# Cross-attention followed by a top-two mixture of experts with residuals

A Trainium2 kernel in Tile, and a series of changes to it. Each change is traced through the code, then its result is given.

Sixteen groups of four batch entries pass through 128 attention units, and steps held in `plan` run between the units and after them. TensorE does the projections and transposes into six shared PSUM banks, VectorE and ScalarE, with GpSimd for a few elementwise steps, do the softmax, normalisation and gating, and GpSimd scatters token rows by expert. The first fifteen groups form three sets: their tokens go to `sent`, are loaded back four blocks at a time by `Quad`, and return through `answers` to `Combine`, which adds them to the `parked` rows and stores to `out`; the last group runs every expert densely and stores its own rows. Data dependencies between tiles order the engines, and the closing loop pins each engine to the order in which the code writes its instructions.

## The inputs

The reference program's inputs, by name, type and shape:

~~~text
x: float32 [64, 128, 128]
ctx_768: float32 [64, 77, 96]
L0_xattn_w_q: float32 [128, 1024]
L0_xattn_w_kv: float32 [96, 2048]
L0_xattn_w_out: float32 [1024, 128]
L0_xattn_b_out: float32 [128]
L0_ffn_router_w: float32 [8, 128]
L0_ffn_w1: float32 [8, 176, 128]
L0_ffn_w2: float32 [8, 128, 176]
L0_ffn_w3: float32 [8, 176, 128]
L0_ffn_sw1: float32 [176, 128]
L0_ffn_sw2: float32 [128, 176]
L0_ffn_sw3: float32 [176, 128]
~~~

## The kernel

This version passes the check below.

~~~python
from contextlib import ExitStack
import concourse.bass as bass
import concourse.tile as tile
from concourse import mybir
from concourse._compat import with_exitstack
from concourse.masks import make_identity
F32 = mybir.dt.float32
BF16 = mybir.dt.bfloat16
I32 = mybir.dt.int32
AF = mybir.ActivationFunctionType
ALU = mybir.AluOpType
AX = mybir.AxisListType
B, NQ, D = 64, 128, 128
NKV, DC = 77, 96
KP = 96
NH, HD = 16, 64
INNER = NH * HD
NT = NH * KP // 128
E, I = 8, 176
IR = I - 128
HI = 64 + IR
W1, W3, WR, W2F, W2R, WALL = 0, 128, 256, 256 + HI, 384 + HI, 512 + HI
G = 4
NG = B // G
SETS = (7, 5, 3)
QUAD = 4
def n_quads(n):
    return -(-(2 * n * G * NQ // 128 + E - 1) // QUAD)
T = G * NQ
TK = G * NKV
EPS = 1e-5
AHEAD = 2
NAT = 3
NHR = 3
NX1 = 3
DW = D + 2
NOWHERE = 1e6
LEAST = 2.0**-126
SCALE = HD ** -0.5
@with_exitstack
def xattn_moe_kernel(
    ctx: ExitStack,
    tc: tile.TileContext,
    x: bass.AP,
    ctxT: bass.AP,
    wqT: bass.AP,
    wkT: bass.AP,
    wvT: bass.AP,
    w_out: bass.AP,
    b_out: bass.AP,
    rwT: bass.AP,
    wx: bass.AP,
    wsh: bass.AP,
    out: bass.AP,
):
    nc = tc.nc
    PSUM = bass.MemoryType.PSUM
    const = ctx.enter_context(tc.tile_pool(name="const", bufs=1))
    grp = ctx.enter_context(tc.tile_pool(name="grp", bufs=2))
    dram = ctx.enter_context(tc.tile_pool(name="dram", bufs=1, space=bass.MemoryType.DRAM))
    small = ctx.enter_context(tc.tile_pool(name="small", bufs=3))
    ps_s = ctx.enter_context(tc.tile_pool(name="ps_s", bufs=1, space=PSUM))
    ps_g = ctx.enter_context(tc.tile_pool(name="ps_g", bufs=6, space=PSUM))
    fold = tc.alloc_tile_pool(name="fold", bufs=1)
    wqT_sb = fold.tile([HD, NH, D], F32, name="wqT_sb")
    wkT_sb = fold.tile([HD, NH, DC], F32, name="wkT_sb")
    wvT_sb = fold.tile([HD, NH, DC], F32, name="wvT_sb")
    wo_sb = fold.tile([HD, NH, D], F32, name="wo_sb")
    nc.sync.dma_start(out=wkT_sb, in_=wkT.rearrange("(h p) d -> p h d", p=HD))
    nc.scalar.dma_start(out=wqT_sb, in_=wqT.rearrange("(h p) d -> p h d", p=HD))
    def load_inputs(g):
        xg = grp.tile([128, G, D], F32, tag="xg", name=f"xg_{g}", bufs=2)
        nc.sync.dma_start(out=xg, in_=x[g * G : (g + 1) * G].rearrange("b t d -> t b d"))
        cT = grp.tile([DC, G, KP], F32, tag="cT", name=f"cT_{g}", bufs=3)
        nc.sync.dma_start(out=cT, in_=ctxT[:, g * G : (g + 1) * G, :])
        return xg, cT
    inputs = {0: load_inputs(0)}
    nc.scalar.dma_start(out=wvT_sb, in_=wvT.rearrange("(h p) d -> p h d", p=HD))
    nc.sync.dma_start(out=wo_sb, in_=w_out.rearrange("(h p) d -> p h d", p=HD))
    bo_sb = const.tile([128, D], F32, name="bo_sb")
    rw_sb = const.tile([D, E], F32, name="rw_sb")
    wsh_sb = const.tile([128, WALL], F32, name="wsh_sb")
    nc.scalar.dma_start(out=bo_sb, in_=b_out.rearrange("(o d) -> o d", o=1).broadcast_to([128, D]))
    nc.sync.dma_start(out=rw_sb, in_=rwT)
    nc.sync.dma_start(out=wsh_sb, in_=wsh)
    ident = const.tile([128, 128], F32, name="ident")
    make_identity(nc, ident)
    mhalf = const.tile([128, G], F32, name="mhalf")
    nc.gpsimd.memset(mhalf, -0.5)
    ats = []
    for i in range(NAT):
        a = const.tile([128, 8, KP], F32, name=f"at_{i}")
        nc.gpsimd.memset(a, 0.0)
        ats.append(a)
    most = max(SETS)
    rows = most * T + 128
    nb = QUAD * n_quads(most)
    rank = const.tile([128, G, E], F32, name="rank")
    upto = const.tile([128, E, E], F32, name="upto")
    first_row = const.tile([128, E], F32, name="first_row")
    block_no = const.tile([128, nb], F32, name="block_no")
    block_row = const.tile([128, nb], F32, name="block_row")
    ones = const.tile([128, 128], BF16, name="ones")
    before = const.tile([128, 128], BF16, name="before")
    dest = const.tile([128, most, 2 * G], F32, name="dest")
    spare = const.tile([128, nb], F32, name="spare")
    hrs = [const.tile([128, T], F32, name=f"hr_{i}") for i in range(NHR)]
    nobody = const.tile([128, DW], F32, name="nobody")
    def iota(to, pattern, base, step):
        nc.gpsimd.iota(to, pattern, base=base, channel_multiplier=step, allow_small_or_imprecise_dtypes=True)
    def more_constants():
        for e in range(E):
            nc.gpsimd.memset(rank[:, :, e : e + 1], float(E - e))
        nc.gpsimd.memset(upto, 0.0)
        for e in range(E):
            nc.gpsimd.memset(upto[:, e, : e + 1], 1.0)
            nc.gpsimd.memset(first_row[:, e : e + 1], float(e * rows))
        iota(block_no, [[1, nb]], 0, 0)
        iota(block_row, [[128, nb]], 0, 0)
        nc.gpsimd.memset(ones, 1.0)
        nc.gpsimd.affine_select(before, ones, [[1, 128]], ALU.is_gt, 0.0, base=0, channel_multiplier=-1)
        iota(dest, [[2 * T, most], [1, 2 * G]], 0, 2 * G)
        iota(spare, [[128, nb]], most * 2 * T, 1)
        for h in hrs:
            nc.gpsimd.memset(h, 0.0)
        nc.gpsimd.memset(nobody, 0.0)
        nc.gpsimd.memset(nobody[:, D : D + 1], NOWHERE)
        for to in sent:
            nc.sync.dma_start(out=to[E * rows :, :], in_=nobody)
    sent = [dram.tile([E * rows + 128, DW], F32, name=f"sent_{i}") for i in range(len(SETS))]
    answers = [dram.tile([most * 2 * T + nb * 128, D], F32, name=f"answers_{i}") for i in range(len(SETS))]
    parked = [dram.tile([128, G, D], F32, name=f"parked_{g}") for g in range(NG)]
    wkq_sb = const.tile([DC, NH, D], F32, name="wkq_sb")
    wvo_sb = const.tile([DC, NH, D], F32, name="wvo_sb")
    def bank(name, p=128):
        return ps_g.tile([128, 512], F32, tag="g", name=name)[:p]
    def fold_weights(dst, left, right, name):
        for q in range(NH // 4):
            pw = bank(f"{name}_{q}", DC)
            for k in range(4):
                h = 4 * q + k
                nc.tensor.matmul(pw[:, k * D : (k + 1) * D], left[:, h, :], right[:, h, :], start=True, stop=True)
            to = dst[:, 4 * q : 4 * q + 4, :].rearrange("p h d -> p (h d)")
            if q % 2 == 0:
                nc.scalar.copy(to, pw)
            else:
                nc.vector.tensor_copy(to, pw)
    fold_weights(wkq_sb, wkT_sb, wqT_sb, "pwq")
    fold_weights(wvo_sb, wvT_sb, wo_sb, "pwv")
    fold.release()
    bat = ctx.enter_context(tc.tile_pool(name="bat", bufs=2))
    ffn = ctx.enter_context(tc.tile_pool(name="ffn", bufs=2))
    per_set = ctx.enter_context(tc.tile_pool(name="per_set", bufs=2))
    class Norm:
        def __init__(self, name, src):
            self.name, self.src = name, src
        def stats(self):
            st = small.tile([128, G, 6], F32, tag="st", name=f"st_{self.name}")
            self.mv = small.tile([128, G, 2], F32, tag="mv", name=f"mv_{self.name}")
            for b in range(G):
                nc.vector.bn_stats(st[:, b, :], self.src[:, b, :])
            for b in range(G):
                nc.vector.bn_aggr(self.mv[:, b, :], st[:, b, :])
            ve = small.tile([128, G], F32, tag="ve", name=f"ve_{self.name}")
            nc.vector.tensor_scalar(ve, self.mv[:, :, 1], EPS, None, ALU.add)
            self.rs = small.tile([128, G], F32, tag="rs", name=f"rs_{self.name}")
            nc.gpsimd.tensor_tensor(self.rs, ve, mhalf, ALU.pow)
        def scale(self, to):
            self.to = to
            for b in range(G):
                nc.vector.tensor_scalar(
                    to[:, b, :], self.src[:, b, :], self.mv[:, b, 0:1], self.rs[:, b : b + 1], ALU.subtract, ALU.mult
                )
        def transposed(self, tag):
            pt = bank(f"pxT_{self.name}")
            for b in range(G):
                nc.tensor.transpose(pt[:, b * 128 : (b + 1) * 128], self.to[:, b, :], ident)
            xT = grp.tile([D, T], F32, tag=tag, name=f"{tag}_{self.name}")
            nc.scalar.copy(xT, pt)
            return xT
    def over_keys(a):
        return a.rearrange("p r (j o) -> p r j o", o=1).broadcast_to([128, 2, 4, NKV])
    class Attention:
        def __init__(self, g):
            self.g = g
            self.xg, self.cT = inputs.pop(g)
            self.norm = Norm(f"a{g}", self.xg)
            self.kx = grp.tile([D, NH, TK], F32, tag="kx", name=f"kx_{g}")
            self.vo, self.aT, self.at = {}, {}, {}
        def normed(self):
            xn = grp.tile([128, G, D], F32, tag="xn", name=f"xn_{self.g}", bufs=1)
            self.norm.scale(xn)
        def transpose(self):
            self.xnT = self.norm.transposed("xnT")
        def residual(self):
            self.x1 = grp.tile([128, G, D], F32, tag="x1", name=f"x1_{self.g}", bufs=NX1)
            nc.gpsimd.tensor_tensor(
                self.x1, self.xg, bo_sb.rearrange("p (o d) -> p o d", o=1).broadcast_to([128, G, D]), ALU.add
            )
        def keys(self, h):
            pk = bank(f"pk_{self.g}_{h}")
            nc.tensor.matmul(
                pk[:, :TK].rearrange("p (b k) -> p b k", k=NKV),
                wkq_sb[:, h, :],
                self.cT[:, :, :NKV],
                start=True,
                stop=True,
            )
            nc.scalar.copy(self.kx[:, h, :], pk[:, :TK])
        def scores(self, b, t):
            n = f"{self.g}_{b}_{t}"
            ts, ks = slice(b * NQ, (b + 1) * NQ), slice(b * NKV, (b + 1) * NKV)
            ps = ps_s.tile([128, 2, 512], F32, tag="s", name=f"ps_{n}")
            for r in range(2):
                h = 8 * t + 4 * r
                nc.tensor.matmul(
                    ps[:, r, : 4 * NKV].rearrange("p (j k) -> p j k", k=NKV),
                    self.xnT[:, ts],
                    self.kx[:, h : h + 4, ks],
                    start=True,
                    stop=True,
                )
            sc = ps[:, :, : 4 * NKV].rearrange("p r (j k) -> p r j k", k=NKV)
            mx = small.tile([128, 2, 4], F32, tag="mx", name=f"mx_{n}")
            nc.vector.tensor_reduce(mx, sc, AX.X, ALU.max)
            full = ats[(2 * (self.g * G + b) + t) % NAT]
            at = full.rearrange("p (r j) k -> p r j k", r=2)[:, :, :, :NKV]
            nc.vector.tensor_tensor(at, sc, over_keys(mx), ALU.subtract)
            self.at[b, t] = full
        def exps(self, b, t):
            at = self.at[b, t].rearrange("p (r j) k -> p r j k", r=2)[:, :, :, :NKV]
            nc.scalar.activation(at, at, AF.Exp, scale=SCALE)
        def weights(self, b, t):
            n = f"{self.g}_{b}_{t}"
            at = self.at[b, t].rearrange("p (r j) k -> p r j k", r=2)[:, :, :, :NKV]
            sm = small.tile([128, 2, 4], F32, tag="sm", name=f"sm_{n}")
            nc.vector.tensor_reduce(sm, at, AX.X, ALU.add)
            ri = small.tile([128, 2, 4], F32, tag="ri", name=f"ri_{n}")
            nc.vector.reciprocal(ri, sm)
            nc.gpsimd.tensor_tensor(at, at, over_keys(ri), ALU.mult)
        def values(self, b):
            self.vo[b] = vo = bat.tile([128, NT, D], F32, tag="vo", name=f"vo_{self.g}_{b}")
            for i in range(3):
                pv = bank(f"pv_{self.g}_{b}_{i}")
                for r in range(4):
                    h, k = divmod(4 * i + r, 3)
                    nc.tensor.matmul(
                        pv[r * 32 : (r + 1) * 32],
                        self.cT[:, b, 32 * k : 32 * (k + 1)],
                        wvo_sb[:, h::4, :],
                        start=True,
                        stop=True,
                    )
                dst = vo[:, i::3, :]
                src = pv.rearrange("p (m d) -> p m d", d=D)
                if i == 1:
                    nc.vector.tensor_copy(dst, src)
                else:
                    nc.scalar.copy(dst, src)
        def transposes(self, b, t):
            n = f"{self.g}_{b}_{t}"
            if t == 0:
                self.aT[b] = bat.tile([128, NT, NQ], F32, tag="aT", name=f"aT_{self.g}_{b}")
            aT = self.aT[b]
            keys = self.at.pop((b, t)).rearrange("p h k -> p (h k)")
            for i, m in enumerate((4, 2)):
                pa = bank(f"pa_{n}_{i}")
                for j in range(m):
                    c = 512 * i + 128 * j
                    nc.tensor.transpose(pa[:, j * NQ : (j + 1) * NQ], keys[:, c : c + 128], ident)
                dst = aT[:, 6 * t + 4 * i : 6 * t + 4 * i + m, :].rearrange("p m q -> p (m q)")
                nc.scalar.copy(dst, pa[:, : m * NQ])
        def out(self, b):
            vo, aT = self.vo.pop(b), self.aT.pop(b)
            py = bank(f"py_{self.g}_{b}")
            for m in range(NT):
                nc.tensor.matmul(py[:, :D], aT[:, m, :], vo[:, m, :], start=(m == 0), stop=(m == NT - 1))
            nc.vector.tensor_tensor(self.x1[:, b, :], py[:, :D], self.x1[:, b, :], ALU.add)
    def wide(a, shape):
        return a.rearrange("p (b o) -> p b o", o=1).broadcast_to(shape)
    def tops(a, shape):
        return a.rearrange("p (o e) -> p o e", o=1).broadcast_to(shape)
    class Set:
        def __init__(self, i, start):
            self.i, self.start, self.n = i, start, SETS[i]
            self.quads = n_quads(self.n)
            self.count = None
            self.scatters = []
            self.answered = []
    hr_no = [0]
    def gated(name, up):
        p1 = bank(f"p1_{name}")
        up(p1, W1, 128)
        p3 = bank(f"p3_{name}")
        up(p3, W3, 128)
        a = ffn.tile([128, T], F32, tag="a", name=f"a_{name}")
        nc.scalar.activation(a, p1, AF.Tanh, scale=0.5)
        u = ffn.tile([128, T], F32, tag="u", name=f"u_{name}")
        nc.vector.scalar_tensor_tensor(u, a, 1.0, p1, ALU.add, ALU.mult)
        h = ffn.tile([128, T], F32, tag="h", name=f"h_{name}", bufs=3)
        nc.vector.tensor_tensor(h, u, p3, ALU.mult)
        return h
    def gated_rest(name, up):
        pr = bank(f"ph_{name}")
        up(pr, WR, HI)
        a = ffn.tile([128, T], F32, tag="a", name=f"ar_{name}")
        nc.scalar.activation(a[:IR], pr[:IR], AF.Tanh, scale=0.5)
        u = ffn.tile([128, T], F32, tag="u", name=f"ur_{name}")
        nc.vector.scalar_tensor_tensor(u[64:HI], a[:IR], 1.0, pr[:IR], ALU.add, ALU.mult)
        hr = hrs[hr_no[0] % NHR]
        hr_no[0] += 1
        nc.vector.tensor_tensor(hr[:IR], u[64:HI], pr[64:HI], ALU.mult)
        return hr
    class Router:
        def __init__(self, g, st, x1):
            self.g, self.st, self.x1 = g, st, x1
            self.j = g - st.start if st else None
            self.norm = Norm(f"f{g}", x1)
        def t3(self, tag):
            return small.tile([128, G, E], F32, tag=tag, name=f"{tag}_{self.g}", bufs=1)
        def t2(self, tag):
            return small.tile([128, G], F32, tag=tag, name=f"{tag}_{self.g}", bufs=1)
        def stats(self):
            self.norm.stats()
        def normed(self):
            self.pay = grp.tile([128, 2, G, DW], F32, tag="pay", name=f"pay_{self.g}", bufs=1)
            self.norm.scale(self.pay[:, 0, :, :D])
        def transpose(self):
            self.x2T = self.norm.transposed("x2T")
            nc.scalar.copy(self.pay[:, 1, :, :D], self.pay[:, 0, :, :D])
        def logits(self):
            pl = bank(f"pl_{self.g}")
            for b in range(G):
                nc.tensor.matmul(
                    pl[:, b * E : (b + 1) * E], self.x2T[:, b * NQ : (b + 1) * NQ], rw_sb, start=True, stop=True
                )
            self.lg = lg = self.t3("lg")
            nc.vector.tensor_copy(lg.rearrange("p b e -> p (b e)"), pl[:, : G * E])
            m = self.t2("gm")
            nc.vector.tensor_reduce(m, lg, AX.X, ALU.max)
            self.sc = sc = self.t3("gsc")
            nc.vector.tensor_tensor(sc, lg, wide(m, sc.shape), ALU.subtract)
            nc.scalar.activation(sc, sc, AF.Exp)
        def first_max(self, src, k):
            mk = self.t2(f"gm{k}")
            nc.vector.tensor_reduce(mk, src, AX.X, ALU.max)
            eq = self.t3(f"geq{k}")
            nc.vector.tensor_tensor(eq, src, wide(mk, src.shape), ALU.is_equal)
            nc.vector.tensor_tensor(eq, eq, rank, ALU.mult)
            ik = self.t2(f"gi{k}")
            nc.vector.tensor_reduce(ik, eq, AX.X, ALU.max)
            nc.vector.tensor_tensor(self.oh[:, k], eq, wide(ik, src.shape), ALU.is_equal)
        def choose(self):
            sc = self.sc
            s = self.t2("gs")
            nc.vector.tensor_reduce(s, sc, AX.X, ALU.add)
            ri = self.t2("gri")
            nc.vector.reciprocal(ri, s)
            nc.vector.tensor_tensor(sc, sc, wide(ri, sc.shape), ALU.mult)
            nc.vector.scalar_tensor_tensor(sc, sc, LEAST, sc, ALU.is_ge, ALU.mult)
            self.oh = small.tile([128, 2, G, E], F32, tag="oh", name=f"oh_{self.g}", bufs=1)
            self.first_max(sc, 0)
            rest = self.t3("grest")
            nc.vector.scalar_tensor_tensor(rest, self.oh[:, 0], -2.0, sc, ALU.mult, ALU.add)
            self.first_max(rest, 1)
        def place(self):
            st, g, j, oh = self.st, self.g, self.j, self.oh
            sel = small.tile([128, G, E], BF16, tag="sel", name=f"sel_{g}", bufs=2)
            nc.vector.tensor_tensor(sel, oh[:, 0], oh[:, 1], ALU.add)
            pr = bank(f"pr_{g}")[:, : G * E]
            nc.tensor.matmul(pr, before, sel.rearrange("p b e -> p (b e)"), start=True, stop=False)
            if j:
                nc.tensor.matmul(
                    pr.rearrange("p (b e) -> p b e", e=E), ones, tops(st.count, [128, G, E]), start=False, stop=False
                )
            for k in range(1, G):
                nc.tensor.matmul(
                    pr[:, k * E :],
                    ones,
                    sel[:, : G - k, :].rearrange("p b e -> p (b e)"),
                    start=False,
                    stop=(k == G - 1),
                )
            at = self.t3("place")
            nc.vector.tensor_tensor(
                at, pr.rearrange("p (b e) -> p b e", e=E), tops(first_row, [128, G, E]), ALU.add
            )
            pos = small.tile([128, 2 * G], F32, tag="pos", name=f"pos_{g}", bufs=1)
            for src, to, by in ((at, pos, 1.0), (self.lg, self.pay[:, :, :, D + 1].rearrange("p c b -> p c b"), 0.5)):
                m = small.tile([128, 2, G, E], F32, tag="picked", name=f"picked_{g}", bufs=2)
                for k in range(2):
                    nc.vector.scalar_tensor_tensor(m[:, k], oh[:, k], by, src, ALU.mult, ALU.mult)
                if to is pos:
                    nc.vector.tensor_reduce(pos, m.rearrange("p c b e -> p (c b) e"), AX.X, ALU.add)
                else:
                    nc.vector.tensor_reduce(to, m, AX.X, ALU.add)
            self.row = small.tile([128, 2 * G], I32, tag="row", name=f"row_{g}", bufs=2)
            nc.vector.tensor_copy(self.row, pos)
            nc.vector.tensor_copy(
                self.pay[:, :, :, D], dest[:, j, :].rearrange("p (c b) -> p c b", c=2)
            )
            count = small.tile([128, E], BF16, tag="count", name=f"count_{g}", bufs=2)
            part = small.tile([128, E], F32, tag="part", name=f"part_{g}", bufs=1)
            nc.vector.tensor_reduce(part, sel.rearrange("p b e -> p e b"), AX.X, ALU.add)
            if j:
                nc.vector.tensor_tensor(count, part, st.count, ALU.add)
            else:
                nc.vector.tensor_copy(count, part)
            st.count = count
        def send(self, c, b):
            st = self.st
            i = c * G + b
            ins = nc.gpsimd.indirect_dma_start(
                out=sent[st.i],
                out_offset=bass.IndirectOffsetOnAxis(ap=self.row[:, i : i + 1], axis=0),
                in_=self.pay[:, c, b, :],
                in_offset=None,
            )
            for other in st.scatters:
                tc.declare_no_dep(ins.ins, other.ins, reason="rows of their own")
            st.scatters.append(ins)
        def up(self, to, c, m):
            nc.tensor.matmul(to[:m], wsh_sb[:, c : c + m], self.x2T, start=True, stop=True)
        def shared_up(self):
            self.h = gated(f"s{self.g}", self.up)
        def shared_rest(self):
            self.hr = gated_rest(f"s{self.g}", self.up)
        def shared_down(self):
            py = bank(f"pf_{self.g}")
            for b in range(G):
                ts = slice(b * NQ, (b + 1) * NQ)
                nc.tensor.matmul(py[:, ts], self.h[:, ts], wsh_sb[:, W2F:W2R], start=True, stop=False)
                nc.tensor.matmul(py[:, ts], self.hr[:, ts], wsh_sb[:, W2R:], start=False, stop=True)
            x1f = self.x1.rearrange("p b d -> p (b d)")
            nc.vector.scalar_tensor_tensor(x1f, py, 0.5, x1f, ALU.mult, ALU.add)
        def park(self):
            nc.sync.dma_start(out=parked[self.g], in_=self.x1)
    class Dense(Router):
        def __init__(self, g, st, x1):
            super().__init__(g, st, x1)
            self.w, self.he, self.hre = {}, {}, {}
        def gates(self):
            sel = self.t3("place")
            nc.vector.tensor_tensor(sel, self.oh[:, 0], self.oh[:, 1], ALU.add)
            self.gate = self.t3("gate")
            nc.vector.scalar_tensor_tensor(self.gate, self.lg, 0.5, sel, ALU.mult, ALU.mult)
        def load(self, e):
            self.w[e] = ffn.tile([128, WALL], F32, tag="w", name=f"w_d{e}", bufs=3 * QUAD)
            nc.sync.dma_start(out=self.w[e], in_=wx[e * 128 : (e + 1) * 128, :])
        def up_of(self, e):
            def up(to, c, m):
                nc.tensor.matmul(to[:m], self.w[e][:, c : c + m], self.x2T, start=True, stop=True)
            return up
        def first(self, e):
            self.he[e] = gated(f"d{e}", self.up_of(e))
        def rest(self, e):
            self.hre[e] = gated_rest(f"d{e}", self.up_of(e))
        def down(self, e):
            py = bank(f"pd_{e}")
            for b in range(G):
                ts = slice(b * NQ, (b + 1) * NQ)
                nc.tensor.matmul(py[:, ts], self.he[e][:, ts], self.w[e][:, W2F:W2R], start=True, stop=False)
                nc.tensor.matmul(py[:, ts], self.hre[e][:, ts], self.w[e][:, W2R:], start=False, stop=True)
            for b in range(G):
                nc.vector.scalar_tensor_tensor(
                    self.x1[:, b, :],
                    py[:, b * NQ : (b + 1) * NQ],
                    self.gate[:, b, e : e + 1],
                    self.x1[:, b, :],
                    ALU.mult,
                    ALU.add,
                )
                if e == E - 1:
                    nc.sync.dma_start(out=out[self.g * G + b], in_=self.x1[:, b, :])
    def values(a, most):
        return nc.values_load_multi_w_load_instructions(
            a,
            engines=[mybir.EngineType.SP],
            min_val=0,
            max_val=most,
            skip_runtime_bounds_check_because="counts and tables lie in this range whatever the inputs",
        )[1]
    def tables(st):
        n = st.i
        nq = QUAD * st.quads
        pc = bank(f"pc_{n}")[:, :E]
        nc.tensor.matmul(pc, ones, st.count, start=True, stop=True)
        def t(tag, *shape):
            return small.tile([128, *shape], F32, tag=tag, name=f"{tag}_{n}", bufs=1)
        cnt = t("cnt", E)
        nc.vector.tensor_copy(cnt, pc)
        end = small.tile([128, E], I32, tag="end", name=f"end_{n}", bufs=1)
        nc.vector.tensor_tensor(end, cnt, first_row, ALU.add)
        ends = values(end[0:1, : E // 2], E * rows - 128) + values(end[0:1, E // 2 :], E * rows - 128)
        for r0 in ends:
            ins = nc.sync.dma_start(out=sent[n][bass.ds(r0, 128), :], in_=nobody)
            for other in st.scatters:
                tc.declare_no_dep(ins.ins, other.ins, reason="rows of their own")
            st.scatters.append(ins)
        nj = st.n * G
        c1 = t("c1", E, nj)
        nc.vector.tensor_tensor(c1, wide(cnt, c1.shape), tops(block_row[:, :nj], c1.shape), ALU.is_gt)
        blocks = t("blocks", E)
        nc.vector.tensor_reduce(blocks, c1, AX.X, ALU.add)
        c2 = t("c2", E, E)
        nc.vector.tensor_tensor(c2, upto, tops(blocks, c2.shape), ALU.mult)
        last = t("last", E)
        nc.vector.tensor_reduce(last, c2, AX.X, ALU.add)
        c3 = t("c3", nq, E)
        nc.vector.tensor_tensor(c3, wide(block_no[:, :nq], c3.shape), tops(last, c3.shape), ALU.is_ge)
        ex = t("ex", nq)
        nc.vector.tensor_reduce(ex, c3, AX.X, ALU.add)
        nc.vector.tensor_tensor(c3, c3, tops(blocks, c3.shape), ALU.mult)
        done = t("done", nq)
        nc.vector.tensor_reduce(done, c3, AX.X, ALU.add)
        r = t("r", nq)
        nc.vector.scalar_tensor_tensor(r, done, -128.0, block_row[:, :nq], ALU.mult, ALU.add)
        nc.vector.scalar_tensor_tensor(r, ex, float(rows), r, ALU.mult, ALU.add)
        st.from_row = per_set.tile([128, nq], I32, tag="from_row", name=f"from_row_{n}")
        nc.vector.tensor_scalar(st.from_row, r, float(E * rows), None, ALU.min)
        st.w_row = per_set.tile([128, nq], I32, tag="w_row", name=f"w_row_{n}")
        nc.vector.tensor_scalar(st.w_row, ex, float(E - 1), 128.0, ALU.min, ALU.mult)
    class Quad:
        def __init__(self, st, q):
            self.st, self.q, self.name = st, q, f"{st.i}_{q}"
        def load(self):
            st = self.st
            self.w = []
            self.xb = ffn.tile([128, QUAD, DW], F32, tag="xb", name=f"xb_{self.name}", bufs=4)
            first = slice(QUAD * self.q, QUAD * (self.q + 1))
            froms = values(st.from_row[0:1, first], E * rows)
            wrows = values(st.w_row[0:1, first], (E - 1) * 128)
            for j in range(QUAD):
                w = ffn.tile([128, WALL], F32, tag="w", name=f"w_{self.name}_{j}", bufs=3 * QUAD)
                ins = nc.sync.dma_start(out=self.xb[:, j, :], in_=sent[st.i][bass.ds(froms[j], 128), :])
                for other in st.scatters:
                    tc.add_manual_dep(
                        ins.ins,
                        other.ins.name,
                        mybir.DependencyInfo(mybir.DependencyClass.Sync, mybir.DependencyReason.DATA),
                        reason="rows of this block",
                    )
                nc.sync.dma_start(out=w, in_=wx[bass.ds(wrows[j], 128), :])
                self.w.append(w)
        def transpose(self):
            pt = bank(f"pt_{self.name}")
            for j in range(QUAD):
                nc.tensor.transpose(pt[:, j * 128 : (j + 1) * 128], self.xb[:, j, :D], ident)
            self.xT = ffn.tile([D, T], F32, tag="xT", name=f"xT_{self.name}")
            nc.scalar.copy(self.xT, pt)
            self.to = small.tile([128, QUAD], I32, tag="to", name=f"to_{self.name}")
            nc.vector.tensor_tensor(
                self.to, self.xb[:, :, D], spare[:, QUAD * self.q : QUAD * (self.q + 1)], ALU.min
            )
        def up(self, to, c, m):
            for j in range(QUAD):
                ts = slice(j * 128, (j + 1) * 128)
                nc.tensor.matmul(to[:m, ts], self.w[j][:, c : c + m], self.xT[:, ts], start=True, stop=True)
        def first(self):
            self.h = gated(self.name, self.up)
        def rest(self):
            self.hr = gated_rest(self.name, self.up)
        def down(self):
            py = bank(f"pq_{self.name}")
            for j in range(QUAD):
                ts = slice(j * 128, (j + 1) * 128)
                nc.tensor.matmul(py[:, ts], self.h[:, ts], self.w[j][:, W2F:W2R], start=True, stop=False)
                nc.tensor.matmul(py[:, ts], self.hr[:, ts], self.w[j][:, W2R:], start=False, stop=True)
            self.y = ffn.tile([128, QUAD, D], F32, tag="y", name=f"y_{self.name}")
            for j in range(QUAD):
                nc.scalar.mul(self.y[:, j, :], py[:, j * 128 : (j + 1) * 128], self.xb[:, j, D + 1 : D + 2])
        def answer(self, j):
            st = self.st
            ins = nc.gpsimd.indirect_dma_start(
                out=answers[st.i],
                out_offset=bass.IndirectOffsetOnAxis(ap=self.to[:, j : j + 1], axis=0),
                in_=self.y[:, j, :],
                in_offset=None,
            )
            for other in st.answered:
                tc.declare_no_dep(ins.ins, other.ins, reason="rows of their own")
            st.answered.append(ins)
    class Combine:
        def __init__(self, st, j):
            self.st, self.j = st, j
        def load(self):
            st, j = self.st, self.j
            self.ya = ffn.tile([128, 3, G, D], F32, tag="ya", name=f"ya_{st.i}_{j}")
            nc.sync.dma_start(out=self.ya[:, 0], in_=parked[st.start + j])
            nc.sync.dma_start(
                out=self.ya[:, 1:].rearrange("p c b d -> p (c b) d"),
                in_=answers[st.i][j * 2 * T : (j + 1) * 2 * T, :].rearrange("(p k) d -> p k d", p=128),
            )
        def add(self):
            for c in range(1, 3):
                nc.vector.tensor_tensor(self.ya[:, 0], self.ya[:, 0], self.ya[:, c], ALU.add)
        def store(self):
            g = self.st.start + self.j
            nc.sync.dma_start(out=out[g * G : (g + 1) * G].rearrange("b t d -> t b d"), in_=self.ya[:, 0])
    units = [(g, b, t) for g in range(NG) for b in range(G) for t in range(2)]
    plan = {}
    def at(when, *steps):
        plan.setdefault(when, []).extend(steps)
    atts = {}
    routers = {}
    sets = []
    def attention_of(g):
        if g not in atts:
            atts[g] = Attention(g)
        return atts[g]
    def prepare(g, k):
        a = attention_of(g)
        if k < 8:
            a.keys(2 * k)
            a.keys(2 * k + 1)
        elif k == 8:
            a.norm.stats()
            a.residual()
        elif k == 9:
            a.normed()
        elif k == 10:
            a.transpose()
    def load_group(g):
        inputs[g] = load_inputs(g)
    for g in range(NG):
        p = 16 * g
        if g + 1 < NG:
            if g + 2 < NG:
                at(p + 3, lambda g=g: load_group(g + 2))
            for k, when in enumerate((0, 1, 3, 4, 5, 7, 8, 9)):
                at(p + when, lambda g=g, k=k: prepare(g + 1, k))
            at(p + 2, lambda g=g: prepare(g + 1, 8))
            at(p + 4, lambda g=g: prepare(g + 1, 9))
            at(p + 6, lambda g=g: prepare(g + 1, 10))
    def route(g, step, *args):
        if g not in routers:
            st = next((s for s in sets if s.start <= g < s.start + s.n), None)
            routers[g] = (Router if st else Dense)(g, st, atts[g].x1)
        getattr(routers[g], step)(*args)
    def routing(g, p, *steps):
        for k, step in steps:
            at(p + k, lambda step=step: route(g, step))
    g = 0
    for i, n in enumerate(SETS):
        sets.append(Set(i, g))
        g += n
    assert g == NG - 1
    for g in range(NG):
        p = 16 * (g + 1)
        routing(g, p, (0, "stats"), (1, "normed"), (2, "transpose"), (3, "logits"), (4, "choose"))
    for st in sets:
        for g in range(st.start, st.start + st.n):
            p = 16 * (g + 1)
            routing(g, p, (6, "place"), (7, "shared_up"), (8, "shared_rest"), (10, "shared_down"), (12, "park"))
            for k in range(4):
                for c in range(2):
                    at(p + 7 + k, lambda g=g, c=c, b=k: routers[g].send(c, b))
        at(p + 7, lambda st=st: tables(st))
        st.ready = p + 14
    end = 16 * NG
    routing(NG - 1, end, (3, "shared_up"), (4, "shared_rest"), (5, "gates"), (5, "shared_down"))
    for e in range(E):
        p = end + 4 + 2 * e
        at(p - 3, lambda e=e: route(NG - 1, "load", e))
        at(p, lambda e=e: route(NG - 1, "first", e))
        at(p + 1, lambda e=e: route(NG - 1, "rest", e))
        at(p + 2, lambda e=e: route(NG - 1, "down", e))
    for st, after in zip(sets, sets[1:] + [None]):
        until = after.ready - 4 if after else end + 10
        for q in range(st.quads):
            quad = Quad(st, q)
            p = st.ready + (until - st.ready) * q // (st.quads - 1)
            at(p - 3, quad.load)
            at(p, quad.transpose)
            at(p + 1, quad.first)
            at(p + 2, quad.rest)
            at(p + 3, quad.down)
            for j in range(QUAD):
                at(p + 4 + j // 2, lambda quad=quad, j=j: quad.answer(j))
        for j in range(st.n):
            c = Combine(st, j)
            at(p + 7 + 2 * j, c.load)
            at(p + 10 + 2 * j, c.add)
            at(p + 11 + 2 * j, c.store)
    def run(when):
        for step in plan.pop(when, ()):
            step()
    def unit(k):
        g, b, t = units[k]
        return attention_of(g), b, t
    for k in (0, 1, 2, 3, 8, 4, 5, 9, 6, 7, 10):
        prepare(0, k)
    if NG > 1:
        load_group(1)
    for k in range(AHEAD):
        a, b, t = unit(k)
        a.scores(b, t)
        a.exps(b, t)
        a.weights(b, t)
        if k == 0:
            more_constants()
    for k in range(len(units) + 1):
        ahead = unit(k + AHEAD) if k + AHEAD < len(units) else None
        if ahead:
            ahead[0].scores(*ahead[1:])
        if k and k % 2 == 0:
            a, b, t = unit(k - 1)
            a.out(b)
        if k == len(units):
            break
        run(2 * k)
        a, b, t = unit(k)
        a.transposes(b, t)
        if ahead:
            ahead[0].exps(*ahead[1:])
        if t == 1:
            a.values(b)
        run(2 * k + 1)
        if ahead:
            ahead[0].weights(*ahead[1:])
    while plan:
        run(min(plan))
    last = {}
    for ins in list(nc.cur_bb.bb.instructions):
        before_it = last.get(ins.engine)
        if before_it is not None:
            tc.add_manual_dep(
                ins,
                before_it.name,
                mybir.DependencyInfo(mybir.DependencyClass.NoSync, mybir.DependencyReason.DATA),
                reason="program order",
            )
        last[ins.engine] = ins
def _laid_out(inputs):
    import numpy as np
    a = {k: np.asarray(v) for k, v in inputs.items()}
    f = np.float32
    def packed(w1, w3, w2):
        w = np.zeros((128, WALL), f)
        w[:, W1:W3] = w1[:128].T
        w[:, W3:WR] = w3[:128].T
        w[:, WR : WR + IR] = w1[128:].T
        w[:, WR + 64 : W2F] = w3[128:].T
        w[:, W2F:W2R] = w2[:, :128].T
        w[:IR, W2R:] = w2[:, 128:].T
        return w
    w1, w2, w3 = (a[f"L0_ffn_w{n}"] for n in (1, 2, 3))
    return {
        "x": a["x"],
        "ctxT": np.pad(a["ctx_768"].transpose(2, 0, 1), ((0, 0), (0, 0), (0, KP - NKV))),
        "wqT": a["L0_xattn_w_q"].T,
        "wkT": a["L0_xattn_w_kv"][:, :INNER].T,
        "wvT": a["L0_xattn_w_kv"][:, INNER:].T,
        "w_out": a["L0_xattn_w_out"],
        "b_out": a["L0_xattn_b_out"],
        "rwT": a["L0_ffn_router_w"].T,
        "wx": np.concatenate([packed(w1[e], w3[e], w2[e]) for e in range(E)]),
        "wsh": packed(a["L0_ffn_sw1"], a["L0_ffn_sw3"], a["L0_ffn_sw2"]),
    }
def kernel(**inputs):
    import numpy as _np
    import concourse.bacc as _bacc
    import concourse.tile as _tile
    from concourse.bass_utils import run_bass_kernel_spmd as _run
    nc = _bacc.Bacc("TRN2", target_bir_lowering=False, num_devices=1)
    arrays, args = {}, []
    for name, v in _laid_out(inputs).items():
        v = _np.ascontiguousarray(v)
        arrays[f"in_{name}_dram"] = v
        args.append(nc.dram_tensor(f"in_{name}_dram", v.shape, mybir.dt.from_np(v.dtype), kind="ExternalInput").ap())
    out = nc.dram_tensor("out_0_dram", (B, NQ, D), F32, kind="ExternalOutput").ap()
    with _tile.TileContext(nc) as tc:
        xattn_moe_kernel(tc, *args, out)
    r = _run(nc, [arrays], core_ids=[0])
    return r.results[0]["out_0_dram"]
~~~

## The check

Each version is built for the chip and then run in the instruction-level simulator with its race detector on. The run must end, and the outputs must be finite and agree with the reference within bounds. A version can fail by a data race (a PSUM bank conflict among them), a semaphore race, a deadlock, NaN or inf, wrong values, a read of memory that it has not written, or a refusal by the build. The simulator fills memory that was never written with NaN and refuses most reads of bytes that still belong to an earlier tile. Tile gives a tile its slot at its first write; tiles of one tag take their slots in the order in which the code first writes them, while other ready work may be reordered; a deadlock over slots is found when the kernel is built.

## Change 1, to the kernel above

~~~diff
--- before.py
+++ after.py
@@ -167,9 +167,15 @@
             nc.gpsimd.tensor_tensor(self.rs, ve, mhalf, ALU.pow)
         def scale(self, to):
             self.to = to
+            shift = small.tile([128, G], F32, tag="shift", name=f"shift_{self.name}")
+            nc.vector.scalar_tensor_tensor(shift, self.mv[:, :, 0], -1.0, self.rs, ALU.mult, ALU.mult)
             for b in range(G):
-                nc.vector.tensor_scalar(
-                    to[:, b, :], self.src[:, b, :], self.mv[:, b, 0:1], self.rs[:, b : b + 1], ALU.subtract, ALU.mult
+                nc.scalar.activation(
+                    to[:, b, :],
+                    self.src[:, b, :],
+                    AF.Identity,
+                    scale=self.rs[:, b : b + 1],
+                    bias=shift[:, b : b + 1],
                 )
         def transposed(self, tag):
             pt = bank(f"pxT_{self.name}")
@@ -253,10 +259,7 @@
                     )
                 dst = vo[:, i::3, :]
                 src = pv.rearrange("p (m d) -> p m d", d=D)
-                if i == 1:
-                    nc.vector.tensor_copy(dst, src)
-                else:
-                    nc.scalar.copy(dst, src)
+                nc.scalar.copy(dst, src)
         def transposes(self, b, t):
             n = f"{self.g}_{b}_{t}"
             if t == 0:
@@ -360,8 +363,9 @@
             nc.vector.scalar_tensor_tensor(sc, sc, LEAST, sc, ALU.is_ge, ALU.mult)
             self.oh = small.tile([128, 2, G, E], F32, tag="oh", name=f"oh_{self.g}", bufs=1)
             self.first_max(sc, 0)
+        def choose_second(self):
             rest = self.t3("grest")
-            nc.vector.scalar_tensor_tensor(rest, self.oh[:, 0], -2.0, sc, ALU.mult, ALU.add)
+            nc.vector.scalar_tensor_tensor(rest, self.oh[:, 0], -2.0, self.sc, ALU.mult, ALU.add)
             self.first_max(rest, 1)
         def place(self):
             st, g, j, oh = self.st, self.g, self.j, self.oh
@@ -548,10 +552,6 @@
                 nc.tensor.transpose(pt[:, j * 128 : (j + 1) * 128], self.xb[:, j, :D], ident)
             self.xT = ffn.tile([D, T], F32, tag="xT", name=f"xT_{self.name}")
             nc.scalar.copy(self.xT, pt)
-            self.to = small.tile([128, QUAD], I32, tag="to", name=f"to_{self.name}")
-            nc.vector.tensor_tensor(
-                self.to, self.xb[:, :, D], spare[:, QUAD * self.q : QUAD * (self.q + 1)], ALU.min
-            )
         def up(self, to, c, m):
             for j in range(QUAD):
                 ts = slice(j * 128, (j + 1) * 128)
@@ -566,6 +566,10 @@
                 ts = slice(j * 128, (j + 1) * 128)
                 nc.tensor.matmul(py[:, ts], self.h[:, ts], self.w[j][:, W2F:W2R], start=True, stop=False)
                 nc.tensor.matmul(py[:, ts], self.hr[:, ts], self.w[j][:, W2R:], start=False, stop=True)
+            self.to = small.tile([128, QUAD], I32, tag="to", name=f"to_{self.name}")
+            nc.vector.tensor_tensor(
+                self.to, self.xb[:, :, D], spare[:, QUAD * self.q : QUAD * (self.q + 1)], ALU.min
+            )
             self.y = ffn.tile([128, QUAD, D], F32, tag="y", name=f"y_{self.name}")
             for j in range(QUAD):
                 nc.scalar.mul(self.y[:, j, :], py[:, j * 128 : (j + 1) * 128], self.xb[:, j, D + 1 : D + 2])
@@ -627,11 +631,11 @@
         if g + 1 < NG:
             if g + 2 < NG:
                 at(p + 3, lambda g=g: load_group(g + 2))
-            for k, when in enumerate((0, 1, 3, 4, 5, 7, 8, 9)):
+            for k, when in enumerate((0, 1, 2, 3, 4, 5, 7, 8)):
                 at(p + when, lambda g=g, k=k: prepare(g + 1, k))
-            at(p + 2, lambda g=g: prepare(g + 1, 8))
-            at(p + 4, lambda g=g: prepare(g + 1, 9))
-            at(p + 6, lambda g=g: prepare(g + 1, 10))
+            at(p + 8, lambda g=g: prepare(g + 1, 8))
+            at(p + 9, lambda g=g: prepare(g + 1, 9))
+            at(p + 10, lambda g=g: prepare(g + 1, 10))
     def route(g, step, *args):
         if g not in routers:
             st = next((s for s in sets if s.start <= g < s.start + s.n), None)
@@ -647,20 +651,20 @@
     assert g == NG - 1
     for g in range(NG):
         p = 16 * (g + 1)
-        routing(g, p, (0, "stats"), (1, "normed"), (2, "transpose"), (3, "logits"), (4, "choose"))
+        routing(g, p, (0, "stats"), (1, "normed"), (2, "transpose"), (3, "logits"), (4, "choose"), (5, "choose_second"))
     for st in sets:
         for g in range(st.start, st.start + st.n):
             p = 16 * (g + 1)
-            routing(g, p, (6, "place"), (7, "shared_up"), (8, "shared_rest"), (10, "shared_down"), (12, "park"))
+            routing(g, p, (7, "place"), (11, "shared_up"), (12, "shared_rest"), (14, "shared_down"), (17, "park"))
             for k in range(4):
                 for c in range(2):
-                    at(p + 7 + k, lambda g=g, c=c, b=k: routers[g].send(c, b))
-        at(p + 7, lambda st=st: tables(st))
-        st.ready = p + 14
+                    at(p + 8 + k, lambda g=g, c=c, b=k: routers[g].send(c, b))
+        at(p + 9, lambda st=st: tables(st))
+        st.ready = p + 15
     end = 16 * NG
-    routing(NG - 1, end, (3, "shared_up"), (4, "shared_rest"), (5, "gates"), (5, "shared_down"))
+    routing(NG - 1, end, (3, "shared_up"), (4, "shared_rest"), (6, "gates"), (6, "shared_down"))
     for e in range(E):
-        p = end + 4 + 2 * e
+        p = end + 5 + 2 * e
         at(p - 3, lambda e=e: route(NG - 1, "load", e))
         at(p, lambda e=e: route(NG - 1, "first", e))
         at(p + 1, lambda e=e: route(NG - 1, "rest", e))
@@ -674,14 +678,14 @@
             at(p, quad.transpose)
             at(p + 1, quad.first)
             at(p + 2, quad.rest)
-            at(p + 3, quad.down)
+            at(p + (4 if after else 3), quad.down)
             for j in range(QUAD):
-                at(p + 4 + j // 2, lambda quad=quad, j=j: quad.answer(j))
+                at(p + 5 + j // 2, lambda quad=quad, j=j: quad.answer(j))
         for j in range(st.n):
             c = Combine(st, j)
-            at(p + 7 + 2 * j, c.load)
-            at(p + 10 + 2 * j, c.add)
-            at(p + 11 + 2 * j, c.store)
+            at(p + 8 + 2 * j, c.load)
+            at(p + 11 + 2 * j, c.add)
+            at(p + 12 + 2 * j, c.store)
     def run(when):
         for step in plan.pop(when, ()):
             step()
~~~

This change computes `Norm.scale` on ScalarE from a new `shift` tile, splits `choose_second` out of `choose`, writes `to` in `down`, and retimes preparation, routing, quads and combining. Two things are to be checked: whether `rs` and `shift` make the activation equal the former subtract-and-multiply, and whether every `w` and `h` slot awaited near `end` is freed by a `down` that does not itself wait on the waiter.

`shift` is `self.mv[:, :, 0]` times -1.0 times `self.rs`, so it holds -mean·rs. The Trainium skill's ScalarE page gives an ACTIVATE as func(scale·in + bias) with per-partition operands. `AF.Identity` with `rs` and that bias yields x·rs - mean·rs, the former (x - mean)·rs.

`end` is 256. The last set's quads transpose at 255, 256, 258, 259, 261, 262, 264, 266 and run `down` three steps later. Counted from quad 1, `w` tiles reach 12 with quad 3, then `w_d0` 13, quad 4 17, quad 5 21, `w_d1` 22, quad 6 26, `w_d2` 27, quad 7 31; tile n needs n - 12 releases. The `down` steps release 4 by 259, 8 by 261, 12 by 262, 17 by 264, 22 by 265. So `w_d1` needs 10 (262) and is read at 263; quad 6 needs 14 (264), read at 265; quad 7 needs 19 (265), read at 267.

At 261 the shared path, quad 2 and quad 3 hold all three `h` slots. `h_d0` waits for quad 2's `down`, next on PE after expert 0's up matmuls, with inputs from 259 and 260.

Verdict: it passes the check.

Result: the version passed the check.

## Change 2, on top of change 1

~~~diff
--- before.py
+++ after.py
@@ -678,14 +678,14 @@
             at(p, quad.transpose)
             at(p + 1, quad.first)
             at(p + 2, quad.rest)
-            at(p + (4 if after else 3), quad.down)
+            at(p + 3, quad.down)
             for j in range(QUAD):
-                at(p + 5 + j // 2, lambda quad=quad, j=j: quad.answer(j))
+                at(p + 3 + j // 2, lambda quad=quad, j=j: quad.answer(j))
         for j in range(st.n):
             c = Combine(st, j)
-            at(p + 8 + 2 * j, c.load)
-            at(p + 11 + 2 * j, c.add)
-            at(p + 12 + 2 * j, c.store)
+            at(p + 6 + 2 * j, c.load)
+            at(p + 8 + 2 * j, c.add)
+    Router._stats = lambda self: self.norm.stats()
     def run(when):
         for step in plan.pop(when, ()):
             step()
@@ -699,14 +699,14 @@
     for k in range(AHEAD):
         a, b, t = unit(k)
         a.scores(b, t)
-        a.exps(b, t)
         a.weights(b, t)
         if k == 0:
             more_constants()
     for k in range(len(units) + 1):
-        ahead = unit(k + AHEAD) if k + AHEAD < len(units) else None
+        ahead = k + AHEAD < len(units)
         if ahead:
-            ahead[0].scores(*ahead[1:])
+            a, b, t = unit(k + AHEAD)
+            a.scores(b, t)
         if k and k % 2 == 0:
             a, b, t = unit(k - 1)
             a.out(b)
@@ -715,13 +715,12 @@
         run(2 * k)
         a, b, t = unit(k)
         a.transposes(b, t)
-        if ahead:
-            ahead[0].exps(*ahead[1:])
         if t == 1:
             a.values(b)
+        if ahead:
+            a, b, t = unit(k + AHEAD)
+            a.weights(b, t)
         run(2 * k + 1)
-        if ahead:
-            ahead[0].weights(*ahead[1:])
     while plan:
         run(min(plan))
     last = {}
~~~

This change retimes `down`, `answer`, `Combine.load` and `Combine.add`, adds `Router._stats`, takes the `c.store` and `exps` calls out of the schedule, and moves `weights` before `run(2 * k + 1)`. Two things are to be checked: whether `ya` of every routed group reaches `out` after `Combine.add`, and whether each `at` buffer holds exponentials of the scaled, shifted scores when `weights` sums it.

`Combine.add` sums the parked rows and both answers into `self.ya[:, 0]`, a tile in SBUF. `out` is written by two printed lines: the `dma_start` in `Combine.store`, and the one in `Dense.down` under `if e == E - 1`. The second serves only group NG - 1 = 15. The first was scheduled by `at(p + 12 + 2 * j, c.store)`, which the diff deletes, so nothing reads `ya` after `c.add`. `SETS` makes 7 + 5 + 3 = 15 routed groups of G = 4. Entries 0 to 59 of the 64 in `out` are never written, and memory filled with NaN stays NaN there.

There is a second fault. `scores` leaves score minus maximum in `at`, and `exps` is the only method that applies `AF.Exp` with `scale=SCALE` to it; both calls are gone. `weights` then normalises raw differences, so attention is wrong in all sixteen groups.

Those numbers are finite, so the unwritten entries decide first. On a chip they would hold whatever the buffer held before, which is equally wrong.

Verdict: it produces NaN or inf.

Result: the version produced NaN or inf.

~~~text
output 0 (64, 128, 128): relative error nan (under 2e-2 is asked for); farthest at (0, 0, 0): nan for -7.853512763977051; 983040 of 1048576 elements are not finite
~~~

## Change 3, to the kernel above

~~~diff
--- before.py
+++ after.py
@@ -69,7 +69,7 @@
     nc.sync.dma_start(out=wkT_sb, in_=wkT.rearrange("(h p) d -> p h d", p=HD))
     nc.scalar.dma_start(out=wqT_sb, in_=wqT.rearrange("(h p) d -> p h d", p=HD))
     def load_inputs(g):
-        xg = grp.tile([128, G, D], F32, tag="xg", name=f"xg_{g}", bufs=2)
+        xg = grp.tile([128, G, D], F32, tag="xg", name=f"xg_{g}", bufs=3)
         nc.sync.dma_start(out=xg, in_=x[g * G : (g + 1) * G].rearrange("b t d -> t b d"))
         cT = grp.tile([DC, G, KP], F32, tag="cT", name=f"cT_{g}", bufs=3)
         nc.sync.dma_start(out=cT, in_=ctxT[:, g * G : (g + 1) * G, :])
@@ -119,7 +119,7 @@
         iota(block_row, [[128, nb]], 0, 0)
         nc.gpsimd.memset(ones, 1.0)
         nc.gpsimd.affine_select(before, ones, [[1, 128]], ALU.is_gt, 0.0, base=0, channel_multiplier=-1)
-        iota(dest, [[2 * T, most], [1, 2 * G]], 0, 2 * G)
+        iota(dest.rearrange("p j k -> p (j k)"), [[128, most * 2 * G]], 0, 1)
         iota(spare, [[128, nb]], most * 2 * T, 1)
         for h in hrs:
             nc.gpsimd.memset(h, 0.0)
~~~

This change gives the `xg` tag three slots instead of two and fills `dest` by one flat iota with step 128 and channel multiplier 1. Two things are to be checked: whether the pools still fit SBUF with the third `xg` slot, and whether the row that `dest` gives each token and choice is the row of `answers` that `Combine.load` reads for it.

When `ffn` is placed, `fold` has been released and `const`, `grp`, `small` and `bat` are held. Per partition, `const` takes 37,792 bytes (`wkq_sb` and `wvo_sb` 8,192 each, `ats` 9,216, `hrs` 6,144, `wsh_sb` 2,496, the rest 3,552), `small` 7,264, and `bat` 2 × 12,288 = 24,576. An `xg` tile is 4 · 128 · 4 = 2,048 bytes, so the third slot takes `grp` from 68,672 to 70,720. The sum is 140,352.

`ffn` asks for `w` 12 × 2,496, `ya` 2 × 6,144, `xb` 4 × 2,080, `h` 3 × 2,048 and two slots of 2,048 for each of `a`, `u`, `xT` and `y`: 73,088 bytes. The Trainium skill's SBUF page leaves about 208 KiB usable, 212,992 bytes, of which about 72,640 remain. `ffn` does not fit, and the build stops there.

The iota is a second fault. It gives `dest` the row 1024·j + 128·k + p, while `Combine.load` splits `(p k)` and reads 1024·j + 8·p + k, so tokens would get each other's answers. That needs a run, and the allocation fails earlier.

Verdict: the build refuses it.

Result: the version was refused by the build.

~~~text
ValueError: Not enough space for pool "ffn" with 71.375 kb per partition, max_allocated=0 in MemoryType.SB. There was 70.78125 kb per partition left
  Pool allocated at kernel.py:152
  line 773, in kernel: xattn_moe_kernel(tc, *args, out)
~~~

## Change 4, on top of change 1

~~~diff
--- before.py
+++ after.py
@@ -530,13 +530,12 @@
         def load(self):
             st = self.st
             self.w = []
-            self.xb = ffn.tile([128, QUAD, DW], F32, tag="xb", name=f"xb_{self.name}", bufs=4)
-            first = slice(QUAD * self.q, QUAD * (self.q + 1))
-            froms = values(st.from_row[0:1, first], E * rows)
-            wrows = values(st.w_row[0:1, first], (E - 1) * 128)
+            self.xb = ffn.tile([128, QUAD, DW], F32, tag="xb", name=f"xb_{self.name}")
             for j in range(QUAD):
-                w = ffn.tile([128, WALL], F32, tag="w", name=f"w_{self.name}_{j}", bufs=3 * QUAD)
-                ins = nc.sync.dma_start(out=self.xb[:, j, :], in_=sent[st.i][bass.ds(froms[j], 128), :])
+                k = QUAD * self.q + j
+                w = ffn.tile([128, WALL], F32, tag="w", name=f"w_{self.name}_{j}", bufs=2 * QUAD)
+                fr = nc.sync.value_load(st.from_row[0:1, k : k + 1], min_val=0, max_val=E * rows)
+                ins = nc.sync.dma_start(out=self.xb[:, j, :], in_=sent[st.i][bass.ds(fr, 128), :])
                 for other in st.scatters:
                     tc.add_manual_dep(
                         ins.ins,
@@ -544,7 +543,8 @@
                         mybir.DependencyInfo(mybir.DependencyClass.Sync, mybir.DependencyReason.DATA),
                         reason="rows of this block",
                     )
-                nc.sync.dma_start(out=w, in_=wx[bass.ds(wrows[j], 128), :])
+                wr = nc.sync.value_load(st.w_row[0:1, k : k + 1], min_val=0, max_val=(E - 1) * 128)
+                nc.sync.dma_start(out=w, in_=wx[bass.ds(wr, 128), :])
                 self.w.append(w)
         def transpose(self):
             pt = bank(f"pt_{self.name}")
@@ -552,6 +552,10 @@
                 nc.tensor.transpose(pt[:, j * 128 : (j + 1) * 128], self.xb[:, j, :D], ident)
             self.xT = ffn.tile([D, T], F32, tag="xT", name=f"xT_{self.name}")
             nc.scalar.copy(self.xT, pt)
+            self.to = small.tile([128, QUAD], I32, tag="to", name=f"to_{self.name}")
+            nc.vector.tensor_tensor(
+                self.to, self.xb[:, :, D], spare[:, QUAD * self.q : QUAD * (self.q + 1)], ALU.min
+            )
         def up(self, to, c, m):
             for j in range(QUAD):
                 ts = slice(j * 128, (j + 1) * 128)
~~~

This change loads each block's row numbers with `value_load`, gives `xb` the pool's two slots and `w` `2 * QUAD`, and also writes a `to` tile in `Quad.transpose`. Two things are to be checked: whether `answer` reads a correctly written `to` now that `transpose` and `down` each allocate one, and whether every `w` slot that `Quad.load` and `Dense.load` need is freed without waiting on that load.

`Quad.transpose` fills a `to` tile from `self.xb[:, :, D]` and `spare`. `Quad.down` then allocates another tile of the same tag, fills it from the same operands and rebinds `self.to`. `answer` starts at p + 5, after `down` at p + 4 or p + 3, so it reads the tile from `down`. The earlier tile has no reader, and its slot comes back after its own write. The rows that `answer` uses are correct.

Tag `w` of pool `ffn` is requested in two methods. `Quad.load` now says `bufs=2 * QUAD`, which is 8. `Dense.load`, outside the diff, still says `bufs=3 * QUAD`, which is 12. Slots belong to the tag, so one tag can have only one count.

Set 0 is ready at 112 + 15 = 127, so its first quad loads at step 124 and sets the count to 8; all later quads agree. `Dense.load` for expert 0 comes at 256 + 5 - 3 = 258 and asks for 12. The two requests contradict each other at that `tile` call, while the kernel is still being traced. No slot has yet been scheduled, so how `w` slots are freed never comes into play, and the build refuses the kernel.

Verdict: the build refuses it.

Result: the version was refused by the build.

~~~text
AssertionError: In a pool, same tags must have the same bufs, align_bytes and offset, but bufs 12 != 8 or align_bytes 32 != 32 or offset None != None for w
  line 695, in run: step()
  line 672, in <lambda>: at(p - 3, lambda e=e: route(NG - 1, "load", e))
  line 647, in route: getattr(routers[g], step)(*args)
  line 452, in load: self.w[e] = ffn.tile([128, WALL], F32, tag="w", name=f"w_d{e}", bufs=3 * QUAD)
~~~

## Change 5, to the kernel above

~~~diff
--- before.py
+++ after.py
@@ -695,14 +695,14 @@
     for k in range(AHEAD):
         a, b, t = unit(k)
         a.scores(b, t)
-        a.exps(b, t)
         a.weights(b, t)
         if k == 0:
             more_constants()
     for k in range(len(units) + 1):
-        ahead = unit(k + AHEAD) if k + AHEAD < len(units) else None
+        ahead = k + AHEAD < len(units)
         if ahead:
-            ahead[0].scores(*ahead[1:])
+            a, b, t = unit(k + AHEAD)
+            a.scores(b, t)
         if k and k % 2 == 0:
             a, b, t = unit(k - 1)
             a.out(b)
@@ -711,13 +711,12 @@
         run(2 * k)
         a, b, t = unit(k)
         a.transposes(b, t)
-        if ahead:
-            ahead[0].exps(*ahead[1:])
         if t == 1:
             a.values(b)
+        if ahead:
+            a, b, t = unit(k + AHEAD)
+            a.weights(b, t)
         run(2 * k + 1)
-        if ahead:
-            ahead[0].weights(*ahead[1:])
     while plan:
         run(min(plan))
     last = {}
~~~

This change takes the `exps` calls out of the main loop and its lead-in, and issues `weights` for the unit ahead before `run(2 * k + 1)`. Two things are to be checked: whether the `ats` buffer that `scores` and `weights` write has no reader left from an earlier unit, and whether that buffer holds exponentials of the scaled, shifted scores when `weights` sums it.

Unit k uses `ats[k % 3]`, because the index is `(2 * (self.g * G + b) + t) % NAT` with NAT = 3. In iteration k, `scores` for unit k + 2 writes the buffer that unit k - 1 used. Its last reader, `transposes` of unit k - 1, was issued one iteration earlier, and the dependency on that tile makes the write wait for it. `weights` for unit k + 2 follows `scores` on the same buffer, and the steps in `run(2 * k + 1)` name no `ats` tile. The buffer has no reader left.

`scores` writes `sc` minus `mx` into `at`: values at or below zero, with zero at the largest score. `exps` is the only method that applies `AF.Exp` with `scale=SCALE` to this buffer, and the diff removes both of its calls. `weights` therefore sums raw differences and multiplies by the reciprocal of that negative sum.

The best-matching key gets weight 0 and the worst gets the most, and `SCALE` is never applied. The quotients are finite and still add to one, so no NaN appears. `out` adds the wrong mixture into `x1` for every batch entry, and the stored result is far from the reference.

Verdict: it gives wrong values.

Result: the version gave wrong values.

~~~text
output 0 (64, 128, 128): relative error 5.529e-01 (under 2e-2 is asked for); farthest at (0, 4, 66): -87.90174102783203 for 22.436975479125977
~~~

## Change 6, to the kernel above

~~~diff
--- before.py
+++ after.py
@@ -651,37 +651,41 @@
     for st in sets:
         for g in range(st.start, st.start + st.n):
             p = 16 * (g + 1)
-            routing(g, p, (6, "place"), (7, "shared_up"), (8, "shared_rest"), (10, "shared_down"), (12, "park"))
+            at(p + 1, lambda g=g: route(g, "_stats"))
+            at(p + 2, lambda g=g: route(g, "normed"))
+            at(p + 3, lambda g=g: route(g, "transpose"))
+            at(p + 4, lambda g=g: route(g, "logits"))
+            at(p + 5, lambda g=g: route(g, "choose"))
+            at(p + 7, lambda g=g: route(g, "place"))
+            at(p + 10, lambda g=g: route(g, "shared_up"))
+            at(p + 11, lambda g=g: route(g, "shared_rest"))
+            at(p + 12, lambda g=g: route(g, "shared_down"))
             for k in range(4):
                 for c in range(2):
-                    at(p + 7 + k, lambda g=g, c=c, b=k: routers[g].send(c, b))
-        at(p + 7, lambda st=st: tables(st))
-        st.ready = p + 14
+                    at(p + 8 + k, lambda g=g, c=c, b=k: routers[g].send(c, b))
+        st.ready = 16 * (st.start + st.n) + 13
+        at(st.ready - 5, lambda st=st: tables(st))
     end = 16 * NG
-    routing(NG - 1, end, (3, "shared_up"), (4, "shared_rest"), (5, "gates"), (5, "shared_down"))
-    for e in range(E):
-        p = end + 4 + 2 * e
-        at(p - 3, lambda e=e: route(NG - 1, "load", e))
-        at(p, lambda e=e: route(NG - 1, "first", e))
-        at(p + 1, lambda e=e: route(NG - 1, "rest", e))
-        at(p + 2, lambda e=e: route(NG - 1, "down", e))
     for st, after in zip(sets, sets[1:] + [None]):
-        until = after.ready - 4 if after else end + 10
+        until = after.ready if after else None
         for q in range(st.quads):
             quad = Quad(st, q)
-            p = st.ready + (until - st.ready) * q // (st.quads - 1)
+            if until:
+                p = st.ready + 2 + (until - 6 - st.ready) * q // st.quads
+            else:
+                p = st.ready + 1 + 3 * q
             at(p - 3, quad.load)
             at(p, quad.transpose)
             at(p + 1, quad.first)
             at(p + 2, quad.rest)
             at(p + 3, quad.down)
             for j in range(QUAD):
-                at(p + 4 + j // 2, lambda quad=quad, j=j: quad.answer(j))
+                at(p + 3 + j // 2, lambda quad=quad, j=j: quad.answer(j))
         for j in range(st.n):
             c = Combine(st, j)
-            at(p + 7 + 2 * j, c.load)
-            at(p + 10 + 2 * j, c.add)
-            at(p + 11 + 2 * j, c.store)
+            at(p + 6 + 2 * j, c.load)
+            at(p + 8 + 2 * j, c.add)
+    Router._stats = lambda self: self.norm.stats()
     def run(when):
         for step in plan.pop(when, ()):
             step()
~~~

This change schedules the sets' routing steps anew beside the existing routing loop, retimes quads and combining, and drops the scheduled `park`, `c.store` and last group's shared and `Dense` expert steps. Two things are to be checked: whether each `parked` tile is written before `Combine.load` reads it, and whether every group's finished rows, the last group's included, are stored to `out`.

`parked[g]` is a DRAM tile with one writer, `nc.sync.dma_start(out=parked[self.g], in_=self.x1)` in `Router.park`. That method was scheduled by `(12, "park")` in the `routing` line that the diff deletes. The new `at` lines name `_stats`, `normed`, `transpose`, `logits`, `choose`, `place` and the three shared steps, but not `park`.

The reader is still scheduled. Set 0 has `st.ready` = 16 · 7 + 13 = 125 and `until` = 205, so its quad 15 has p = 127 + 74 · 15 // 16 = 196, and `c.load` for j = 0 stands at step 202. Its first instruction copies `parked[0]` into `self.ya[:, 0]`. Nothing has written that tile, so all of it is the NaN fill. On a chip the copy would bring in stale DRAM bytes, and the residual would be lost all the same.

`out` is a second fault. `c.store` is gone for the fifteen routed groups, and the `Dense` `down` steps that store the last group are gone too, so no row is written. That shows only when outputs are compared; the read of `parked[0]` comes earlier in the run.

Verdict: it produces NaN or inf.

Result: the version produced NaN or inf.

~~~text
NonfiniteError: parked_0_125 has 65536 nan elements, 100%
~~~

## Change 7, on top of change 1

~~~diff
--- before.py
+++ after.py
@@ -552,6 +552,10 @@
                 nc.tensor.transpose(pt[:, j * 128 : (j + 1) * 128], self.xb[:, j, :D], ident)
             self.xT = ffn.tile([D, T], F32, tag="xT", name=f"xT_{self.name}")
             nc.scalar.copy(self.xT, pt)
+            self.to = small.tile([128, QUAD], I32, tag="to", name=f"to_{self.name}")
+            nc.vector.tensor_tensor(
+                self.to, self.xb[:, :, D], spare[:, QUAD * self.q : QUAD * (self.q + 1)], ALU.min
+            )
         def up(self, to, c, m):
             for j in range(QUAD):
                 ts = slice(j * 128, (j + 1) * 128)
@@ -566,10 +570,6 @@
                 ts = slice(j * 128, (j + 1) * 128)
                 nc.tensor.matmul(py[:, ts], self.h[:, ts], self.w[j][:, W2F:W2R], start=True, stop=False)
                 nc.tensor.matmul(py[:, ts], self.hr[:, ts], self.w[j][:, W2R:], start=False, stop=True)
-            self.to = small.tile([128, QUAD], I32, tag="to", name=f"to_{self.name}")
-            nc.vector.tensor_tensor(
-                self.to, self.xb[:, :, D], spare[:, QUAD * self.q : QUAD * (self.q + 1)], ALU.min
-            )
             self.y = ffn.tile([128, QUAD, D], F32, tag="y", name=f"y_{self.name}")
             for j in range(QUAD):
                 nc.scalar.mul(self.y[:, j, :], py[:, j * 128 : (j + 1) * 128], self.xb[:, j, D + 1 : D + 2])
@@ -678,7 +678,7 @@
             at(p, quad.transpose)
             at(p + 1, quad.first)
             at(p + 2, quad.rest)
-            at(p + (4 if after else 3), quad.down)
+            at(p + 4, quad.down)
             for j in range(QUAD):
                 at(p + 5 + j // 2, lambda quad=quad, j=j: quad.answer(j))
         for j in range(st.n):
~~~

This change writes `to` in `Quad.transpose` rather than in `Quad.down`, and places `down` at `p + 4` for the last set as for the others. Two things are to be checked: whether the three `to` slots are freed by `answer` before later quads need them, and whether every `w` slot awaited by a last-set or `Dense` load is freed by matmuls that do not queue behind that load's users.

`to` has three slots. The last set's quads 0 to 7 transpose at 255, 256, 258, 259, 261, 262, 264, 266, so quad 3's `to` at 259 waits for quad 0's answers at 260 and 261. Those need quad 0's `y`, from its `down` at 259, listed before quad 3's transpose. Quads 4 and 5 follow the `down` steps of quads 1 and 2, at 260 and 262. The `to` slots come back.

`w` has 12 slots. Counted from quad 1, SP loads quads 1 to 3 (12 tiles), `w_d0` (13), quad 4 (17), quad 5 (21), then `w_d1` (22), which needs ten releases. Quad 1 gives four at 260, quad 2 four more at 262, and expert 0's `down` the ninth at 263. Quad 5's last tile takes that one, and quads 3, 4 and 5 hold all 12.

Step 263 lists expert 0's `down`, expert 1's `first`, then quad 3's `down`, and the closing loop pins PE to that order. `first` reads `w_d1`; `w_d1` waits for a quad 3 tile; quad 3's `down` stands behind `first`. Quads 4 and 5 free theirs at 265 and 266, later still. The circle is closed.

Verdict: it deadlocks.

Result: the version deadlocked.

~~~text
DeadlockException: Deadlock detected!
Tile w_d1_11875 (needed by I-11876, InstDMACopy from kernel.py::453) is waiting for a slot of tag 'w' of pool 'ffn' (bufs=12); all of that tag's slots are held by w_2_3_0_11646, w_2_3_1_11649, w_2_3_2_11652, w_2_3_3_11655, w_2_4_0_11746, w_2_4_1_11749, w_2_4_2_11752, w_2_4_3_11755, w_2_5_0_11841, w_2_5_1_11844, w_2_5_2_11847, w_2_5_3_11850.
If the tiles on a line above must be live at the same time, raise bufs= for their tag or give some of them another tag.
  line 776, in kernel: with _tile.TileContext(nc) as tc:
~~~
